# A change to a kernel

A Trainium2 kernel in raw Bass. Each change is traced through the code before it is run; then its result is given, and at the end why.

## The inputs

From the reference program:

~~~python
kernel_name = 'mk_seq_preln_d1_jaxref_r4_f49497'
_drawn_inputs = setup_inputs
def setup_inputs(seed: int=0):
    np.random.seed(seed)
    _w = jnp.asarray
    def _L0_attn_setup():
        import jax, jax.numpy as jnp
        import numpy as np
        D_MODEL = 512
        GN_EPS = 1e-05
        key = jax.random.key(seed)
        ks = jax.random.split(key, 6)
        B, T, D = (4, 512, D_MODEL)
        s = 1.0 / np.sqrt(D)
        return {'x': jax.random.normal(ks[0], (B, T, D), dtype=jnp.float32), 'Wr': jax.random.normal(ks[1], (D, D), dtype=jnp.float32) * s, 'Wk': jax.random.normal(ks[2], (D, D), dtype=jnp.float32) * s, 'Wv': jax.random.normal(ks[3], (D, D), dtype=jnp.float32) * s, 'Wo': jax.random.normal(ks[4], (D, D), dtype=jnp.float32) * s, 'decay': jnp.ones((D,), dtype=jnp.float32) * 0.99, 'gn_weight': jnp.ones((D,), dtype=jnp.float32), 'gn_bias': jnp.zeros((D,), dtype=jnp.float32)}
    _L0_attn_in = _L0_attn_setup()
    def _L0_ffn_setup():
        import jax, jax.numpy as jnp
        import numpy as np
        E = 64
        K = 4
        H = 512
        I = 384
        C = 64
        B, S = (1, 512)
        key = jax.random.key(seed)
        ks = jax.random.split(key, 8)
        sh = 1.0 / np.sqrt(H).astype(np.float32)
        si = 1.0 / np.sqrt(I).astype(np.float32)
        return {'x': jax.random.normal(ks[0], (B, S, H), jnp.float32), 'w_router': jax.random.normal(ks[1], (E, H), jnp.float32) * sh, 'w_gate': jax.random.normal(ks[2], (E, H, I), jnp.float32) * sh, 'w_up': jax.random.normal(ks[3], (E, H, I), jnp.float32) * sh, 'w_down': jax.random.normal(ks[4], (E, I, H), jnp.float32) * si, 'w_sh_gate': jax.random.normal(ks[5], (H, I), jnp.float32) * sh, 'w_sh_up': jax.random.normal(ks[6], (H, I), jnp.float32) * sh, 'w_sh_down': jax.random.normal(ks[7], (I, H), jnp.float32) * si}
    _L0_ffn_in = _L0_ffn_setup()
    _d = {'L0_attn_x': _L0_attn_in['x'], 'L0_attn_Wr': _L0_attn_in['Wr'], 'L0_attn_Wk': _L0_attn_in['Wk'], 'L0_attn_Wv': _L0_attn_in['Wv'], 'L0_attn_Wo': _L0_attn_in['Wo'], 'L0_attn_decay': _L0_attn_in['decay'], 'L0_attn_gn_weight': _L0_attn_in['gn_weight'], 'L0_attn_gn_bias': _L0_attn_in['gn_bias'], 'L0_ffn_w_router': _L0_ffn_in['w_router'], 'L0_ffn_w_gate': _L0_ffn_in['w_gate'], 'L0_ffn_w_up': _L0_ffn_in['w_up'], 'L0_ffn_w_down': _L0_ffn_in['w_down'], 'L0_ffn_w_sh_gate': _L0_ffn_in['w_sh_gate'], 'L0_ffn_w_sh_up': _L0_ffn_in['w_sh_up'], 'L0_ffn_w_sh_down': _L0_ffn_in['w_sh_down']}
    _x0 = _d['L0_attn_x']
    _d['L0_attn_x'] = jax.random.normal(jax.random.fold_in(jax.random.key(seed), 1), (2, 1024, 512), dtype=_x0.dtype)
    del _x0
    return _d
def setup_inputs(seed=0):
    import zlib
    import numpy as np
    out = dict(_drawn_inputs(seed))
    spreads = {'L0_attn_decay': (0.9900000095367432, 0.2),
     'L0_attn_gn_weight': (1.0, 0.2),
     'L0_attn_gn_bias': (0.0, 0.1)}
    factors = {}
    for name, (base, spread) in spreads.items():
        noise = np.random.default_rng([zlib.crc32(name.encode()), seed]).standard_normal(out[name].shape)
        drawn = base * np.exp(spread * noise) if base else spread * noise
        out[name] = jnp.asarray(drawn.astype(out[name].dtype))
    for name, factor in factors.items():
        out[name] = (out[name] * factor).astype(out[name].dtype)
    return out
~~~

## The kernel

This version passes the check below. Parts that the changes do not touch are left out, as marked.

~~~python
import math
from contextlib import ExitStack
import concourse.bass as bass
from concourse import mybir
F32 = mybir.dt.float32
F32R = mybir.dt.float32r
U32 = mybir.dt.uint32
I32 = mybir.dt.int32
BF16 = mybir.dt.bfloat16
F16 = mybir.dt.float16
ALU = mybir.AluOpType
ACT = mybir.ActivationFunctionType
AX = mybir.AxisListType
P = 128
SEQS, T, D = 2, 1024, 512
TOKENS = SEQS * T
KC = D // P
TILES = T // P
HALF = 512
STEPS = KC * T // HALF
E, TOPK, I, C = 64, 4, 384, 64
IC = I // P
ROW = D + E
LN_EPS = 1e-5
SENTINEL, TAKEN = -3.0e38, -3.3e38
NORMS = 2 * TILES + 1
MEMBER = 4096.0
GROUPS = E // 4
MOST = math.log(1e10)
PAIRS = E // 2
W = KC * I
SLOTS = 3
PIECES = 1
FILL = 2 * PIECES * 16
ADD = 16
LEAD = 3
TAIL = 3
SHARED = TOKENS // P - LEAD
LATE = TOKENS // P - LEAD
FIRST = 1
# ... lines 41 to 46 stand in the diff
        def sem(name):
            return ctx.enter_context(nc.semaphore(name))
        def sem2(name):
            return [sem(f"{name}{u}") for u in range(2)]
        bank = [ctx.enter_context(nc.psum_tensor(f"bank{i}", [P, 512], F32)) for i in range(8)]
        ps_r, ps_k, ps_v, ps_t = bank[0:2], bank[2:4], bank[4:6], bank[6:8]
        ps_y, ps_l, ps_mean = [ps_r[0], ps_v[0], ps_r[1], ps_v[1]], ps_k, ps_k[1]
        ps_g, ps_u, ps_xt, ps_ht, ps_d = bank[0:2], bank[2:4], bank[4], bank[5], bank[6:8]
        start = (nc.sbuf_base + 63) // 64 * 64
        top = [start]
        def room(size):
            at = top[0]
            top[0] += size
            return at
        def tile(name, shape, dt=F32, at=None):
            size = 4
            for n in shape[1:]:
                size *= n
            return nc.alloc_sbuf_tensor_at(name, shape, dt, offset=room((size + 31) // 32 * 32) if at is None else at)
        K4 = 4 * T
        ident = tile("ident", [P, P])
        ident_half = tile("ident_half", [P, P], BF16)
        mean_mat = tile("mean_mat", [P, P])
# ... lines 70 to 76 stand in the diff
        wo_at = room(2 * KC * D * 4)
        wo_hi, wo_lo = (tile(f"wo_{n}", [P, KC, D], F32R, at=wo_at + i * KC * D * 4) for i, n in enumerate(("hi", "lo")))
        row_w, row_b = tile("row_w", [P, D]), tile("row_b", [P, D])
        w_at = [room(2 * 3 * W * 4) for _ in range(2)]
        assert 3 * 2 * KC * P == 2 * W
        w_parts = tile("w_parts", [P, KC, 3, 2, KC, P], F32R, at=w_at[0])
        w_hi, w_lo = ([w_parts[:, :, i, side, :, :] for i in range(3)] for side in range(2))
        ring_at = w_at[0] + 16 * K4
        RING = 4
        ring = [tile(f"ring{i}", [P, D], at=ring_at + i * 2048) for i in range(RING)]
        assert ring_at + RING * 2048 <= top[0]
        xhi_at = room(4 * K4)
        x_at = (xhi_at, w_at[0] + 12 * K4)
        x_hi, x_lo = ([tile(f"x_{part}{h}", [P, KC, HALF], F32R, at=x_at[h] + side * 2 * K4) for h in range(2)]
                      for side, part in enumerate(("hi", "lo")))
        scale_at, inv_at, out_at = room(4 * K4), room(4 * K4), room(8 * K4)
        scale, inv = tile("scale", [P, KC, T], at=scale_at), tile("inv", [P, KC, T], at=inv_at)
        out_parts = tile("out_parts", [P, 4, 2, KC, 2 * P], F32R, at=out_at)
        def out_half(side, c, h):
            return out_parts[:, 2 * h:2 * h + 2, side, c, :]
        def out_tile(side, c, i):
# ... lines 98 to 100 left out
        raw = [tile(f"{n}_raw", [P, KC, D], at=out_at + i * 2 * K4) for i, n in enumerate(("wr", "wv", "wk", "wo"))]
# ... lines 102 to 106 left out
        row = tile("row", [P, D], at=st_at)
        pos_i = tile("pos_i", [P, T], I32, at=st_at)
        xin_at, xn_at, xw_at = room(K4), room(K4), room(K4)
        xin = [tile(f"xin{u}", [P, D], at=a) for u, a in enumerate((xin_at, xin_at + 2048, st_at + 2048))]
        xn = [tile(f"xn{u}", [P, D], at=xn_at + u * 2048) for u in range(2)]
        kv = tile("kv", [P, HALF], at=xw_at)
        x2_second = tile("x2_second", [P, TILES, D], at=inv_at)
        x2 = [ring[n % RING] for n in range(TILES)] + [x2_second[:, n, :] for n in range(TILES)]
        xw_spots = [xw_at, xw_at + 2048, vx_at, vx_at + 2048]
        xw_ring = [tile(f"xw_ring{i}", [P, D], at=a) for i, a in enumerate(xw_spots)]
        xw = [xw_ring[n % 4] for n in range(TILES)] + [tile(f"xw{n}", [P, D], at=(xin_at if n < 2 else scale_at) + n * 2048) for n in range(TILES)]
        xwT_ring = [tile(f"xwT{i}", [P, KC, P], at=a) for i, a in enumerate((rx_at, rx_at + 2048, vx_at, vx_at + 2048))]
# ... lines 119 to 155 left out
        assert 4 * ROW * 4 + W * 4 + 2 * 2048 <= 2 * KC * D * 4 + 2 * D * 4
        sg = [tile(f"sg{n}", [P, I], at=None if n < 1 else xw_at) for n in range(2)]
        guT = [tile(f"guT{n}", [P, IC, P], at=None if n < 1 else st_at + 2048) for n in range(2)]
        y, y_low = tile("y", [P, D], F32R, at=ramp_at), tile("y_low", [P, D], F32R, at=logits_at)
        ym = [tile(f"ym{u}", [P, D], at=None if u < 1 else xw_at + I * 4) for u in range(2)]
        same = [tile(f"same{u}", [P, P], F32R) for u in range(2)]
        y_whole = tile("y_whole", [P, D], at=ramp_at)
        y_last = tile("y_last", [P, D], at=logits_at)
        across = tile("across", [P, P], at=logits_at + TILES * (E + 4) * 4)
        other_tok = [tile(f"other_tok{i}", [P, n * C], F16, at=a)
                     for i, (n, a) in enumerate(((16, key_at), (8, wo_at + 2 * KC * D * 4 + 2 * D * 4 - 1024), (8, xw_at + I * 4 + 2048)))]
        last_tok = tile("last_tok", [P, P], F16, at=st_at + 2048 + I * 4)
        late_at = inv_at + (LATE - TILES) * 2048
        yS = tile("yS", [P, 3, D], at=late_at)
# ... lines 170 to 173 left out
        extra = [[tile(f"extra{k}{e}", [P, W], at=a) for e, a in enumerate(places)]
                 for k, places in enumerate(((extra_at, extra_at + W * 4), (xin_at, wo_at + 4 * ROW * 4), (vx_at, extra_at - W * 4)))]
# ... lines 176 to 178 left out
        w_sb = [tile(f"w_sb{n}", [P, 3, 2, W], at=a) for n, a in enumerate(w_at)]
# ... lines 180 to 217 left out
        def batch(j):
            k = j - FIRST
            if k == SHARED - 1:
                return k - 1, k
            return tuple(t for t in (k - 2, k - 1) if t >= 0) if 0 < k < SHARED and k % 2 else ()
        def landed(j, u):
            return (2 * j + 1 + u + sum(len(batch(b)) for b in range(j + u))) * ADD
        def added_in(t):
            return next(j for j in range(GROUPS) if t in batch(j))
        def turned_stores(i):
            return 16 * len(range(i, LATE, 4))
        def need(eng, s, v):
            if v > 0:
                eng.wait_ge(s, v)
        dec_in, vectors_in = sem("dec_in"), sem("vectors_in")
        raw_in = [sem(f"raw_in{i}") for i in range(4)]
        router_in = sem("router_in")
        sh_full = sem("sh_full")
        ident_steps = sem("ident_steps")
        const_ready = sem("const_ready")
        setup = sem("setup")
# ... lines 239 to 245 stand in the diff
        xn_ready = sem("xn_ready")
        xn_turned = sem("xn_turned")
        xhi_ready, xlo_ready = sem("xhi_ready"), sem("xlo_ready")
        r_ready, k_ready, v_ready = sem("r_ready"), sem("k_ready"), sem("v_ready")
        sig_done, vcopy_done = sem("sig_done"), sem("vcopy_done")
        rscaled, vscaled = sem("rscaled"), sem("vscaled")
        kv_done, out_done = sem("kv_done"), sem("out_done")
        dve_seq = sem("dve_seq")
        pool_seq = sem("pool_seq")
        gpart_ready = sem("gpart_ready")
        gmean_ready = sem("gmean_ready")
        stat_done = sem("stat_done")
        outhi_done, outlo_done = sem("outhi_done"), sem("outlo_done")
        row_ready = sem("row_ready")
        xrow_done = sem("xrow_done")
        y_ready = sem("y_ready")
        x2_done, xw_ready = sem("x2_done"), sem("xw_ready")
        xw_turned, xwT_ready = sem("xw_turned"), sem("xwT_ready")
        logit_ready, logit_copied = sem("logit_ready"), sem("logit_copied")
        x2_stored, xw_stored, xwT_stored = ([sem(f"{n}{i}") for i in range(4)] for n in ("x2_stored", "xw_stored", "xwT_stored"))
        mask_ready, diff_ready, wgt_ready = sem("mask_ready"), sem("diff_ready"), sem("wgt_ready")
# ... lines 267 to 283 left out
        same_ready, midx_ready, m_ready = sem2("same_ready"), sem2("midx_ready"), sem2("m_ready")
        pair_tok_ready = sem("pair_tok_ready")
        added = sem("added")
        def xin_place(n):
            if n < TILES and n not in (4, 5):
                i = n % 6
                return ring[i], ring_full[i], 16 * (n // 6 + 1)
            if n < TILES:
                return xin[n % 2], xin_full[n % 2], 16
            i, u = divmod(n - TILES, 3)
            return xin[u], xin_full[u], 16 * (i + 1 + (u < 2))
        def xc_place(n):
            i = n % RING if n < TILES else (n - TILES) // 2
            before = 2 if i < 2 else 1
            return x2[n], ring_full[i], 16 * (before + (n // RING if n < TILES else TILES // RING) + 1)
        def tile_part(x, n):
            h, i = divmod(n % TILES, TILES // 2)
            return x[h][:, :, i * P:(i + 1) * P]
        def outputs(i, c):
            return raw[i][:, :, c * P:(c + 1) * P]
        def x_bank(n):
            return (ps_t[0], ps_t[1], ps_k[1], ps_v[1])[n] if n < 4 else ps_t[n % 2 if n < TILES else 1]
# ... lines 306 to 312 stand in the diff
            def then(self, ins, apart=False):
                self.n += 1
                ins.then_inc(self.s, 1)
                self.eng.wait_ge(self.s, self.base + self.n)
                if apart:
                    self.eng.nop(nofuse=True)
        block = ctx.enter_context(nc.Block())
        @block.sync
        def _(sp):
            def load_x(n, place):
                dst, full, _ = place(n)
                sp.dma_start(dst[:, :], x[n * P:(n + 1) * P, :]).then_inc(full, 16)
            def load_matrix(p, k):
                if k < 2 and p > SLOTS:
                    sp.wait_ge((g_ready, u_ready)[k][p % 2], p // 2 - 1)
                fill_matrix(sp, p, k)
            def load_down(p):
                sp.wait_ge(d_ready[p % 2], p // 2 - 1)
                fill_matrix(sp, p, 2)
            def load_shared_tile(t):
                sp.dma_start(xS[:, t % 2, :, :].rearrange("p c t -> p (c t)"),
                             xt_dram[t]).then_inc(xS_full[t % 2], 16)
            for n in range(2):
                load_x(n, xin_place)
            for n in range(2, 4):
# ... lines 338 to 345 stand in the diff
            sp.dma_start(router_sb[:, :, :], w_router.rearrange("(p c) n -> p c n", c=KC)).then_inc(router_in, 16)
            for n in range(6, TILES + 2):
                sp.wait_ge(xn_ready, n - 6 + 1 if n < TILES else n - TILES + 5)
                load_x(n, xin_place)
            sp.wait_ge(xn_ready, TILES)
            for n in range(RING):
                load_x(n, xc_place)
            sp.wait_ge(out_done, STEPS)
            load_x(TILES + 2, xin_place)
            for n in range(RING, TILES):
                sp.wait_ge(xn_ready, TILES + n - RING + 1)
                load_x(TILES + n - 1, xin_place)
                sp.wait_ge(x2_stored[n % RING], 16)
                sp.wait_ge(xw_ready, n - RING + 1)
                load_x(n, xc_place)
            sp.wait_ge(xn_ready, 2 * TILES - 3)
            load_x(2 * TILES - 1, xin_place)
            def load_second_rows(c):
                n = TILES + 2 * c
                sp.wait_ge(vscaled, STEPS + KC + c + 1)
                sp.dma_start(x2_second[:, 2 * c:2 * c + 2, :],
# ... lines 367 to 373 left out
            for k, w in enumerate((sh_gate, sh_up, sh_down)):
# ... lines 375 to 409 left out
            for i, (p, n) in enumerate(((0, 16), (16, 8), (24, 8))):
# ... lines 411 to 429 left out
        def _(pool):
# ... lines 431 to 438 left out
            def powers(count):
                for _ in range(count):
                    n = norms[0]
                    pool.wait_ge(var_ready, n + 1)
                    pool.tensor_tensor(rstd[n % 4][:, :], var_eps[n % 4][:, :], minus_half[:, :],
                                       ALU.pow).then_inc(rstd_ready, 1)
                    norms[0] += 1
            powers(1)
            pool.memset(mean_mat[:, :], 1.0 / P)
            pool.memset(ones[:, :], 1.0).then_inc(const_ready, 1)
            powers(3)
            def low(i, c):
                pool.wait_ge(hi_ready[i], c + 1)
                pool.tensor_tensor(w_lo[i][:, c, :, :], outputs(i, c), w_hi[i][:, c, :, :].bitcast(F32),
                                   ALU.subtract).then_inc(lo_ready[i], 1)
            pool.wait_ge(xn_ready, 4)
            low(0, 0)
            low(0, 1)
            low(2, 0)
            low(2, 1)
            low(0, 2)
            low(2, 2)
# ... lines 461 to 467 stand in the diff
                t = slice(h * HALF, (h + 1) * HALF)
                pool.wait_ge(vcopy_done, s + 1)
                if b == 0:
                    pool.wait_ge(inv_made, c + 1)
                pool.tensor_tensor(v_sb[u][:, :], v_sb[u][:, :], inv[:, c, t], ALU.mult).then_inc(vscaled, 1)
                pool.wait_ge(sig_done, s + 1)
                pool.tensor_tensor(r_sb[u][:, :], r_sb[u][:, :], scale[:, c, t], ALU.mult).then_inc(rscaled, 1)
            def out_low(s):
                u, c, h = s % 2, s % KC, s % STEPS // KC
                pool.wait_ge(outhi_done, s + 1)
                pool.tensor_tensor(out_half(1, c, h), by_quarter(r_sb[u][:, :]), out_half(0, c, h).bitcast(F32),
                                   ALU.subtract).then_inc(outlo_done, 1)
            def add_row(n):
                b = n // TILES
                _, full, value = xc_place(n)
                pool.wait_ge(row_ready, b + 1)
                pool.wait_ge(full, value)
                pool.tensor_tensor(x2[n][:, :], x2[n][:, :], row[:, :], ALU.add).then_inc(xrow_done, 1)
            def mask_weights(b):
                pool.wait_ge(exp_done, b + 1)
                pool.wait_ge(mask_ready, 2 * (b + 1))
                pool.tensor_tensor(wgt[:, :, :], wgt[:, :, :], mask[:, :, :], ALU.mult).then_inc(masked, 1)
            def scale_weights(b):
                pool.wait_ge(sums_ready, b + 1)
                pool.tensor_tensor(wgt[:, :, :], wgt[:, :, :], wsum[:, :, :].to_broadcast([P, TILES, E]),
                                   ALU.mult).then_inc(wgt_ready, 1)
            def shift_x():
                u = norms[0] % 4
                i, turned = divmod(norms[0] - TILES - 2, 2)
                if i >= 2:
                    pool.wait_ge(*((xn_ready, TILES + i) if turned else (xw_ready, i - 1)))
                powers(1)
                pool.wait_ge(rstd_ready, norms[0])
                pool.tensor_tensor(shift[u][:, :], neg_mean[u][:, :], rstd[u][:, :], ALU.mult).then_inc(shift_ready, 1)
            def store_weights(b):
                pool.wait_ge(wgt_ready, b + 1)
                pool.dma_start(xw_dram[b * T:(b + 1) * T, D:ROW].rearrange("(i p) e -> p i e", p=P),
                               wgt[:, :, :]).then_inc(wgt_stored, 16)
# ... lines 506 to 512 stand in the diff
                    pool.tensor_copy(ident_half[:, :], ident[:, :])
                    pool.iota(ramp[:, :], pattern=[[-1, HALF]], base=TOKENS, channel_multiplier=0,
                              allow_small_or_imprecise_dtypes=True).then_inc(const_ready, 1)
                if s:
                    out_low(s - 1)
            out_low(STEPS - 1)
            powers(2)
            add_row(0)
            add_row(1)
            for i in range(TILES):
                shift_x()
                if i + 1 < TILES:
                    shift_x()
                if i + 2 < TILES:
                    add_row(i + 2)
            for s in range(STEPS, 2 * STEPS):
                scale_step(s)
                if s > STEPS:
                    out_low(s - 1)
                if s == STEPS + 2:
                    mask_weights(0)
# ... lines 534 to 537 left out
            powers(1)
            add_row(TILES)
            add_row(TILES + 1)
            for n in range(TILES, 2 * TILES):
                powers(1)
# ... lines 543 to 591 left out
        def _(act):
            def turned_x(n):
                act.wait_ge(xn_turned, n + 1)
                if n == TILES:
                    act.wait_ge(k_ready, STEPS)
                act.activation(tile_part(x_hi, n), x_bank(n)[:, :].rearrange("p (c t) -> p c t", c=KC),
                               ACT.Copy).then_inc(xhi_ready, 1)
            def step(s):
# ... lines 600 to 614 left out
                act.activation(v_sb[u][:, :], ps_v[u][:, :], ACT.Copy).then_inc(vcopy_done, 1)
            def out_high(s):
# ... lines 617 to 623 left out
                act.activation(out_half(0, c, h), by_quarter(r_sb[u][:, :]), ACT.Copy).then_inc(outhi_done, 1)
            def norm_x(n, m):
# ... lines 626 to 628 left out
                act.activation(xn[n % 2][:, :], xin_place(n)[0][:, :], ACT.Identity, scale=rstd[u][:, :],
                               bias=shift[u][:, :]).then_inc(xn_ready, 1)
            def norm_xw(n):
# ... lines 632 to 636 left out
                act.activation(xw[n][:, :], x2[n][:, :], ACT.Identity, scale=rstd[u][:, :],
                               bias=shift[u][:, :]).then_inc(xw_ready, 1)
            def turned_xw(n):
# ... lines 640 to 649 left out
                act.activation(xwT[n][:, :, :], ps_t[n % 2 if b else 0][:, :].rearrange("p (c t) -> p c t", c=KC),
                               ACT.Copy).then_inc(xwT_ready, 1)
            def store_residual(n):
                act.wait_ge(x2_done, n + 1)
                act.dma_start(out[n * P:(n + 1) * P, :], x2[n][:, :]).then_inc(x2_stored[n % 4], 16)
            def store_normed(n):
                act.wait_ge(xw_ready, n + 1)
                act.dma_start(xw_dram[n * P:(n + 1) * P, 0:D], xw[n][:, :]).then_inc(xw_stored[n % 4], 16)
            def store_late(t):
                act.wait_ge(yS_ready, t + 1)
                act.dma_start(out[(LATE + t) * P:(LATE + t + 1) * P, :], x2[LATE + t][:, :]).then_inc(late_stored, 16)
            def store_turned(n):
                act.wait_ge(xwT_ready, n + 1)
                act.dma_start(xt_dram[n], xwT[n][:, :, :].rearrange("p c t -> p (c t)")).then_inc(xwT_stored[n % 4], 16)
            def take_logits(n):
                act.wait_ge(logit_ready, n + 1)
                if n == TILES:
                    act.wait_ge(mask_ready, 2)
                act.activation(logits[:, n % TILES, 0:E], ps_l[n % 2][:, 0:E], ACT.Copy).then_inc(logit_copied, 1)
            def exponentials(b):
                act.wait_ge(diff_ready, 2 * (b + 1))
                act.activation(wgt[:, :, :], wgt[:, :, :], ACT.Exp).then_inc(exp_done, 1)
            def output_weights():
# ... lines 673 to 679 stand in the diff
            act.activation(dec[:, 1, :], dec[:, 0, :], ACT.Sigmoid).then_inc(setup, 1)
            def high(i, c):
                act.wait_ge(raw_in[i], 16)
                act.activation(w_hi[i][:, c, :, :], outputs(i, c), ACT.Copy).then_inc(hi_ready[i], 1)
            act.wait_ge(setup, 2)
            act.activation(dec[:, 3, :], dec[:, 2, :], ACT.Ln).then_inc(setup, 1)
            turned_x(0)
            high(0, 0)
            turned_x(1)
            turned_x(2)
            turned_x(3)
            high(1, 0)
            high(0, 1)
            high(2, 0)
            high(1, 1)
            high(2, 1)
            for c in range(2, KC):
                for i in range(3):
                    high(i, c)
            act.wait_ge(setup, 3)
            act.wait_ge(const_ready, 1)
# ... lines 701 to 718 stand in the diff
            turned_x(TILES)
            norm_x(TILES + 1, 1)
            norm_xw(0)
            for i in range(TILES):
                store_residual(i)
                store_normed(i)
                turned_xw(i)
                store_turned(i)
                if i + 1 < TILES:
                    turned_x(TILES + 1 + i)
                    norm_xw(i + 1)
                if i + 2 < TILES:
                    norm_x(TILES + 2 + i, 3 + 2 * i)
                if i:
                    take_logits(i - 1)
            take_logits(TILES - 1)
            for s in range(STEPS, 2 * STEPS):
                step(s)
                if s > STEPS:
                    out_high(s - 1)
                if s == STEPS + 1:
# ... lines 740 to 758 left out
            def turned_tokens(j, u):
                act.wait_ge(xg_turned[u], j + 1)
                need(act, u_ready[1 - u], j + u)
                act.activation(xT[:, :, :], ps_xt[:, :].rearrange("p (c t) -> p c t", c=KC),
                               ACT.Copy).then_inc(xT_ready[u], 1)
# ... lines 764 to 786 left out
            def shared_out(t):
# ... lines 788 to 793 left out
                act.activation(yS[:, t % 3, :], ps_d[1][:, :], ACT.Copy).then_inc(yS_ready, 1)
            def pair_out(j, u):
# ... lines 796 to 799 left out
                act.activation(y_to, pair_bank(j, u)[:, :], ACT.Copy, scale=wcol[j % 3][u][:, :]).then_inc(y_out[u], 1)
# ... lines 801 to 826 left out
            def shared_turn_copy(t):
                act.wait_ge(gu_turned[2], t + 1)
                need(act, d_ready[2], t)
                act.activation(guT[1][:, :, :], ps_xt[:, 0:I].rearrange("p (c t) -> p c t", c=IC),
                               ACT.Copy).then_inc(guT_ready[2], 1)
# ... lines 832 to 845 left out
        def _(dve):
# ... lines 847 to 867 left out
            def x_stats(n):
                x_tile, full, value = xin_place(n)
                dve.wait_ge(full, value)
                row_stats(x_tile, shifted=n > TILES)
            def x_norm(n):
                if n >= 4:
                    dve.wait_ge(xn_turned, n - 1)
                normalise(xin_place(n)[0], xn_place(n)).then_inc(xn_ready, 1)
# ... lines 876 to 881 left out
            def step(s):
# ... lines 883 to 885 left out
                dve.tensor_tensor(kv[:, :], ps_k[u][:, :], v_sb[u][:, :], ALU.mult).then_inc(kv_done, 1)
                dve.wait_ge(kv_done, s + 1)
                seq.then(dve.tensor_tensor_scan(state[u][:, :], ones[:, :].to_broadcast([P, HALF]), kv[:, :],
                                                0.0 if h == 0 else carry[:, c:c + 1], ALU.mult, ALU.add))
                if h == 0:
                    seq.then(dve.tensor_copy(carry[:, c:c + 1], state[u][:, HALF - 1:HALF]))
                dve.wait_ge(rscaled, s + 1)
                dve.tensor_tensor(r_sb[u][:, :], state[u][:, :], r_sb[u][:, :], ALU.mult).then_inc(out_done, 1)
                dve.wait_ge(out_done, s + 1)
                dve.bn_stats(gstats[:, s % STEPS, :], r_sb[u][:, :]).then_inc(stat_done, 1)
            def partition_mean(b):
                dve.wait_ge(stat_done, (b + 1) * STEPS)
                dve.nop(nofuse=True)
                dve.bn_aggr(gmv[:, :], gstats[:, :, :].rearrange("p a b -> p (a b)")).then_inc(gpart_ready, 1)
            def partition_variance(b):
                dve.wait_ge(gmean_ready, 2 * b + 1)
                dve.wait_ge(gpart_ready, 2 * b + 1)
                seq.then(dve.tensor_copy(gtmp[:, 0:1], ps_mean[:, 0:1]))
                seq.then(dve.tensor_tensor(gtmp[:, 1:2], gmv[:, 0:1], gtmp[:, 0:1], ALU.subtract))
                dve.scalar_tensor_tensor(out=gtmp[:, 2:3], in0=gtmp[:, 1:2], scalar=gtmp[:, 1:2], in1=gmv[:, 1:2],
                                         op0=ALU.mult, op1=ALU.add).then_inc(gpart_ready, 1)
            def sequence_variance(b):
                dve.wait_ge(gmean_ready, 2 * b + 2)
                give_variance(ps_mean[:, 1:2])
            def sequence_row(b):
# ... lines 911 to 917 stand in the diff
                dve.wait_ge(y_ready, n + 1)
                dve.wait_ge(xrow_done, n + 1)
                dve.scalar_tensor_tensor(out=x2[n][:, :], in0=ps_y[n % 4][:, :], scalar=grstd[:, :], in1=x2[n][:, :],
                                         op0=ALU.mult, op1=ALU.add).then_inc(x2_done, 1)
                dve.wait_ge(x2_done, n + 1)
                row_stats(x2[n], shifted=n < TILES)
            def second_norm(n):
                normalise(x2[n], xw[n]).then_inc(xw_ready, 1)
            def pick(b, h):
                tiles = slice(h * TILES // 2, (h + 1) * TILES // 2)
                dve.wait_ge(logit_copied, b * TILES + tiles.stop)
                for i in range(tiles.start, tiles.stop):
                    dve.max(top8[:, i, :], logits[:, i, 0:E]).then_inc(dve_seq, 1)
                    seq.n += 1
                dve.wait_ge(dve_seq, seq.n)
                seq.then(dve.tensor_copy(pick8[:, tiles, 0:TOPK], top8[:, tiles, 0:TOPK]))
                dve.wait_ge(xn_turned, 2 * TILES)
                need(dve, wgt_stored, 16 * b)
                dve.tensor_tensor(wgt[:, tiles, :], logits[:, tiles, 0:E],
                                  top8[:, tiles, 0:1].to_broadcast([P, TILES // 2, E]), ALU.subtract).then_inc(diff_ready, 1)
                dve.wait_ge(diff_ready, 2 * b + h + 1)
# ... lines 939 to 944 left out
            def make_keys(b):
                dve.wait_ge(mask_turned, 2 * (b + 1))
                dve.scalar_tensor_tensor(out=key[:, 0:HALF], in0=ps_t[0][:, :], scalar=MEMBER, in1=ramp[:, :],
# ... lines 948 to 965 left out
            x_stats(0)
            dve.wait_ge(setup, 1)
            dve.tensor_scalar(dec[:, 2, :], dec[:, 1, :], 1e-7, None, ALU.max).then_inc(setup, 1)
            for n in range(1, 4):
                x_stats(n)
                x_norm(n - 1)
            x_norm(3)
            for n in range(4):
                x_low(n)
            for c in range(KC):
                dve.wait_ge(hi_ready[1], c + 1)
                dve.tensor_tensor(w_lo[1][:, c, :, :], outputs(1, c), w_hi[1][:, c, :, :].bitcast(F32),
                                  ALU.subtract).then_inc(lo_ready[1], 1)
            dve.wait_ge(setup, 3)
            seq.then(dve.tensor_scalar(dec[:, 4, :], dec[:, 3, :], -1.0, None, ALU.mult))
            def exponents(c):
                dve.tensor_scalar(inv[:, c, :], pos_i[:, :], dec[:, 4, c:c + 1], MOST,
                                  ALU.mult, ALU.min).then_inc(power_ready, 1)
            exponents(0)
            exponents(1)
            for n in (4, 5):
                x_stats(n)
            for n in (4, 5):
                x_norm(n)
# ... lines 990 to 1010 stand in the diff
            partition_mean(0)
            x_stats(TILES)
            partition_variance(0)
            x_norm(TILES)
            sequence_variance(0)
            sequence_row(0)
            x_low(TILES)
            residual(0)
            x_stats(TILES + 1)
            for i in range(TILES):
                norms[1] += 1
                if i + 1 < TILES:
                    norms[1] += 1
                    residual(i + 1)
                    if i + 2 < TILES:
                        x_stats(TILES + 2 + i)
                if i + 1 < TILES:
                    x_low(TILES + 1 + i)
            dve.wait_ge(const_ready, 3)
            seq.then(dve.tensor_scalar(ramp[E:P, :], ramp[E:P, :], -float(HALF), None, ALU.add))
            for s in range(STEPS, 2 * STEPS):
# ... lines 1032 to 1143 left out
            def columns(j, u):
                k = D + 2 * j + u
# ... lines 1146 to 1165 left out
                if shared:
                    turn_copy(j, 1)
                    low_part(j, 0)
                else:
                    turn_copy(j, 1)
                merged_out(j, 0)
                same_tokens(j, 1)
            for j in range(GROUPS):
                group(j)
            merged_out(GROUPS - 1, 1)
        @block.tensor
        def _(pe):
            def turn_x(n):
                pe.wait_ge(xn_ready, n + 1)
                if n == 5:
                    pe.wait_ge(rows_copied, 1)
                if n >= 4:
                    pe.wait_ge(xlo_ready, n - 1 if n < TILES else n)
                for c in range(KC):
                    ins = pe.transpose(x_bank(n)[:, c * P:(c + 1) * P], chunk(xn_place(n)[:, :], c), ident[:, :])
                ins.then_inc(xn_turned, 1)
# ... lines 1187 to 1197 stand in the diff
                    pe.wait_ge(x2_done, KC + 1 + i)
                    need(pe, (sig_done, vcopy_done)[i], STEPS - 1)
                parts = []
                for k in range(KC):
                    hi, lo = w_hi[i][:, 0, k, :], w_lo[i][:, 0, k, :]
                    parts += [(hi, x_hi[0][:, k, :]), (hi, x_lo[0][:, k, :]), (lo, x_hi[0][:, k, :])]
                size = len(parts) // 2
                for n in range(half * size, (half + 1) * size):
                    w, xp = parts[n]
                    ins = pe.matmul((ps_r, ps_v)[i][0][:, :], w, xp, start=(n == 0), stop=(n == 2 * size - 1))
                if half:
                    ins.then_inc((r_ready, v_ready)[i], 1)
            def step(s):
                u, c, h = s % 2, s % KC, s % STEPS // KC
                if s == STEPS:
                    pe.wait_ge(logit_copied, TILES - 1)
                if s == STEPS + 1:
                    pe.wait_ge(x2_done, TILES)
                    pe.wait_ge(logit_copied, TILES)
                if s == 0:
                    pe.wait_ge(xhi_ready, TILES // 2)
                elif s % STEPS in (0, KC):
                    pe.wait_ge(xlo_ready, s // STEPS * TILES + (h + 1) * TILES // 2)
                for i, (ps, free, ready) in enumerate(((ps_r, sig_done, r_ready), (ps_v, vcopy_done, v_ready),
                                                       (ps_k, kv_done, k_ready))):
                    if s == STEPS and i < 2:
                        continue
                    if s < KC:
                        pe.wait_ge(hi_ready[i], s + 1)
# ... lines 1227 to 1234 stand in the diff
                        parts += [(hi, x_hi[h][:, k, :]), (hi, x_lo[h][:, k, :]), (lo, x_hi[h][:, k, :])]
                    if s == 0:
                        parts = parts[0::3] + parts[2::3] + parts[1::3]
                    for n, (w, xp) in enumerate(parts):
                        if s == 0 and n == KC:
                            pe.wait_ge(lo_ready[i], 1)
                        if s == 0 and n == 2 * KC:
                            pe.wait_ge(xlo_ready, TILES // 2)
                        ins = pe.matmul(ps[u][:, :], w, xp, start=(n == 0), stop=(n == len(parts) - 1))
                    ins.then_inc(ready, 1)
            def average(b, n):
                pe.wait_ge(gpart_ready, 2 * b + n + 1)
                pe.matmul(ps_mean[:, n:n + 1], mean_mat[:, :], gmv[:, 0:1] if n == 0 else gtmp[:, 2:3],
                          start=True, stop=True).then_inc(gmean_ready, 1)
            def project(n):
                i, b = n % TILES, n // TILES
                if i in (0, 4):
                    pe.wait_ge(outlo_done, b * STEPS + (KC if i == 0 else STEPS))
                if i < 4:
                    pe.wait_ge((sig_done, vcopy_done)[i % 2], (b + 1) * STEPS - 1 + i // 2)
                if i >= 4:
                    pe.wait_ge(x2_done, n - 3)
                parts = []
                for c in range(KC):
                    hi, lo = out_tile(0, c, i), out_tile(1, c, i)
                    parts += [(hi, wo_hi[:, c, :]), (hi, wo_lo[:, c, :]), (lo, wo_hi[:, c, :])]
                for m, (o, w) in enumerate(parts):
                    ins = pe.matmul(ps_y[n % 4][:, :], o, w, start=(m == 0), stop=(m == len(parts) - 1))
                ins.then_inc(y_ready, 1)
            def turn_xw(n):
# ... lines 1265 to 1273 left out
                for c in range(KC):
                    ins = pe.transpose(ps_t[bank_n][:, c * P:(c + 1) * P], chunk(xw[n][:, :], c), ident[:, :])
# ... lines 1276 to 1286 left out
            def turn_masks(b, h):
# ... lines 1288 to 1291 left out
                for i in range(TILES // 2):
                    ins = pe.matmul(ps_t[0][h * E:(h + 1) * E, i * P:(i + 1) * P], mask[:, h * (TILES // 2) + i, :],
# ... lines 1294 to 1311 left out
            for s in range(STEPS):
# ... lines 1313 to 1315 left out
                for n in turned_after(s):
# ... lines 1317 to 1354 left out
            def late_product(t, w, chunks=range(KC)):
                ps, ready = ((ps_g[1], g_ready[2]), (ps_u[1], u_ready[2]))[w]
                need(pe, (sg_ready, gu_ready)[w][2], t)
                for c in chunks:
                    ins = pe.matmul(ps[:, 0:I], xwT[LATE + t][:, c, :], sh_gu[w][:, c, :],
# ... lines 1360 to 1379 left out
            def turn_late(t, ps):
                pe.wait_ge(gu_ready[2], t + 1)
                need(pe, guT_ready[2], t)
                for c in range(IC):
                    ins = pe.transpose(ps[:, c * P:(c + 1) * P], sg[1][:, c * P:(c + 1) * P], ident[:, :])
# ... lines 1385 to 1399 left out
            def turn_tokens(j, u):
                pe.wait_ge(xg_full[j % 2][u], 16 * (j // 2 + 1))
                need(pe, xT_ready[1 - u], j + u)
                for c in range(KC):
                    ins = pe.transpose(ps_xt[:, c * P:(c + 1) * P], chunk(xg[j % 2][u][:, 0:D], c), ident[:, :])
# ... lines 1405 to 1444 left out
            def gate_and_up(j, u):
                pe.wait_ge(xT_ready[u], j + 1)
                for k, (ps, ready) in enumerate(((ps_g[0], g_ready[u]), (ps_u[0], u_ready[u]))):
                    weights_in(2 * j + u, k)
                    need(pe, (sg_ready, gu_ready)[k][1 - u], j + u)
                    for c in range(KC):
                        for e in range(2):
                            ins = pe.matmul(ps[e * C:(e + 1) * C, 0:I], xT[:, c, e * C:(e + 1) * C],
# ... lines 1453 to 1511 left out
def kernel(**inputs):
# ... lines 1513 to 1518 left out
    for name in _ARGS:
# ... lines 1520 to 1526 left out
        args.append(nc.dram_tensor(f"in_{name}", a.shape, _mybir.dt.from_np(a.dtype), kind="ExternalInput").ap())
    shape = inputs["L0_attn_x"].shape
    out = nc.dram_tensor("out_dram", (shape[0] * shape[1], shape[2]), F32, kind="ExternalOutput").ap()
# ... lines 1530 to 1532 left out
~~~

## The check

Each version is built for the chip and then run in the instruction-level simulator with its race detector on. The run must end, and the outputs must be finite and agree with the reference within bounds. A version can fail by a data race, a semaphore race, a deadlock, NaN or inf, wrong values, a read of memory that it has not written, or a refusal by the build. The simulator fills memory that was never written with NaN and refuses most reads of bytes that still belong to an earlier tile.

## Change 1, to the kernel above

~~~diff
--- before.py
+++ after.py
@@ -41,6 +41,7 @@
 def moe_block(nc, x, wr, wk, wv, wo, decay, gn_w, gn_b, w_router, w_gate, w_up, w_down,
               sh_gate, sh_up, sh_down, out):
     xw_dram = nc.dram_tensor("xw_dram", [TOKENS, ROW], F32, kind="Internal").ap()
+    rows_dram = nc.dram_tensor("rows_dram", [2, D], F32, kind="Internal").ap()
     xt_dram = nc.dram_tensor("xt_dram", [TOKENS // P, P, D], F32, kind="Internal").ap()
     tok_dram = nc.dram_tensor("tok_dram", [E, C], F16, kind="Internal").ap()
     with ExitStack() as ctx:
@@ -70,7 +71,7 @@
         ones = tile("ones", [P, 1])
         minus_half = tile("minus_half", [P, 1])
         dec = tile("dec", [P, 5, KC])
-        gnw_sb, gnb_sb = tile("gnw_sb", [P, KC]), tile("gnb_sb", [P, KC])
+        vectors = tile("vectors", [P, 2, KC])
         ramp_at = room(HALF * 4)
         ramp = tile("ramp", [P, HALF], at=ramp_at)
         router_sb = tile("router_sb", [P, KC, E])
@@ -239,7 +240,7 @@
         power_ready, inv_made = sem("power_ready"), sem("inv_made")
         hi_ready, lo_ready = ([sem(f"{n}_ready_{m}") for m in "rvk"] for n in ("hi", "lo"))
         wo_hi_ready, wo_lo_ready = sem("wo_hi_ready"), sem("wo_lo_ready")
-        rows_ready, rows_copied = sem("rows_ready"), sem("rows_copied")
+        rows_ready, rows_copied, rows_stored, rows_in = sem("rows_ready"), sem("rows_copied"), sem("rows_stored"), sem("rows_in")
         xin_full, ring_full = [sem(f"xin_full{u}") for u in range(3)], [sem(f"ring_full{i}") for i in range(RING)]
         var_ready, rstd_ready = sem("var_ready"), sem("rstd_ready")
         shift_ready = sem("shift_ready")
@@ -306,7 +307,7 @@
         def xn_place(n):
             return xw_ring[n - 2] if n in (2, 3) else xn[n % 2]
         def turned_after(s):
-            return {0: (4,), 1: (5,), 2: (6, 7)}.get(s, ())
+            return {1: (4, 5), 2: (6, 7)}.get(s, ())
         class Steps:
             def __init__(self, eng, s):
                 self.eng, self.s, self.base, self.n = eng, s, 0, 0
@@ -338,8 +339,8 @@
                 load_x(n, xin_place)
             for i, w in enumerate((wr, wv, wk)):
                 sp.dma_start(raw[i][:, :, :], w.rearrange("(p c) n -> p c n", c=KC)).then_inc(raw_in[i], 16)
-            sp.dma_start(gnw_sb[:, :], gn_w.rearrange("(c p) -> p c", p=P), allow_slow_non_contiguous=True).then_inc(vectors_in, 16)
-            sp.dma_start(gnb_sb[:, :], gn_b.rearrange("(c p) -> p c", p=P), allow_slow_non_contiguous=True).then_inc(vectors_in, 16)
+            sp.dma_start(vectors[:, 0, :], gn_w.rearrange("(c p) -> p c", p=P), allow_slow_non_contiguous=True).then_inc(vectors_in, 16)
+            sp.dma_start(vectors[:, 1, :], gn_b.rearrange("(c p) -> p c", p=P), allow_slow_non_contiguous=True).then_inc(vectors_in, 16)
             sp.dma_start(raw[3][:, :, :], wo.rearrange("(c p) n -> p c n", p=P)).then_inc(raw_in[3], 16)
             for n in range(4, 6):
                 load_x(n, xin_place)
@@ -461,7 +462,7 @@
             powers(2)
             low(0, 3)
             low(2, 3)
-            powers(1)
+            powers(2)
             def scale_step(s):
                 u, b, c = s % 2, s // STEPS, s % KC
                 h = s % STEPS // KC
@@ -506,7 +507,6 @@
             for s in range(STEPS):
                 scale_step(s)
                 if s == 1:
-                    powers(1)
                     pool.memset(logits[:, :, E:], SENTINEL)
                     pool.memset(pick8[:, :, TOPK:], SENTINEL)
                     pool.wait_ge(ident_steps, 2)
@@ -673,7 +673,7 @@
                 act.wait_ge(vectors_in, 16 * 2)
                 act.wait_ge(raw_in[3], 16)
                 for c in range(KC):
-                    act.activation(wo_hi[:, c, :], raw[3][:, c, :], ACT.Copy, scale=gnw_sb[:, c:c + 1]).then_inc(wo_hi_ready, 1)
+                    act.activation(wo_hi[:, c, :], raw[3][:, c, :], ACT.Copy, scale=vectors[:, 0, c:c + 1]).then_inc(wo_hi_ready, 1)
             act.dma_start(dec[:, 0, :], decay.rearrange("(c p) -> p c", p=P),
                           allow_slow_non_contiguous=True).then_inc(dec_in, 16)
             act.wait_ge(dec_in, 16)
@@ -701,18 +701,26 @@
             for c in range(KC):
                 act.activation(scale[:, c, :], pos_i[:, :], ACT.Exp, scale=dec[:, 3, c:c + 1]).then_inc(setup, 1)
             act.wait_ge(rows_ready, 1)
-            act.activation(row_w[:, :], ps_t[1][:, :], ACT.Copy).then_inc(rows_copied, 1)
+            act.activation(row_b[0:2, :], ps_t[1][0:2, :], ACT.Copy).then_inc(rows_copied, 1)
             for c in range(KC):
                 act.wait_ge(power_ready, c + 1)
                 act.activation(inv[:, c, :], inv[:, c, :], ACT.Exp).then_inc(inv_made, 1)
-            act.wait_ge(rows_ready, 2)
-            act.activation(row_b[:, :], ps_k[1][:, :], ACT.Copy).then_inc(rows_copied, 1)
+            act.wait_ge(rows_copied, 1)
+            act.dma_start(rows_dram, row_b[0:2, :]).then_inc(rows_stored, 16)
             for s in range(STEPS):
                 step(s)
+                if s == 1:
+                    for n in turned_after(s):
+                        turned_x(n)
                 if s:
                     out_high(s - 1)
-                for n in turned_after(s):
-                    turned_x(n)
+                if s == 2:
+                    for n in turned_after(s):
+                        turned_x(n)
+                if s == 3:
+                    act.wait_ge(rows_stored, 16)
+                    for r, rows_of_all in enumerate((row_w, row_b)):
+                        act.dma_start(rows_of_all[:, :], rows_dram[r:r + 1, :].to_broadcast([P, D])).then_inc(rows_in, 16)
                 if s == 0:
                     output_weights()
             out_high(STEPS - 1)
@@ -911,7 +919,7 @@
                 seq.then(dve.tensor_copy(grstd[:, :], take_power()[:, :]))
                 seq.then(dve.tensor_tensor(grow[:, :], gtmp[:, 0:1], grstd[:, :], ALU.mult))
                 if b == 0:
-                    dve.wait_ge(rows_copied, 2)
+                    dve.wait_ge(rows_in, 16 * 2)
                 seq.then(dve.tensor_scalar(row[:, :], row_w[:, :], grow[:, :], None, ALU.mult))
                 dve.tensor_tensor(row[:, :], row_b[:, :], row[:, :], ALU.subtract).then_inc(row_ready, 1)
             def residual(n):
@@ -990,21 +998,21 @@
             exponents(2)
             exponents(3)
             x_stats(6)
+            x_stats(7)
             x_norm(6)
+            x_norm(7)
             dve.wait_ge(const_ready, 2)
             for s in range(STEPS):
                 if s in (3, 4):
                     for c in (2 * s - 6, 2 * s - 5):
                         dve.wait_ge(wo_hi_ready, c + 1)
-                        dve.scalar_tensor_tensor(out=wo_lo[:, c, :], in0=raw[3][:, c, :], scalar=gnw_sb[:, c:c + 1],
+                        dve.scalar_tensor_tensor(out=wo_lo[:, c, :], in0=raw[3][:, c, :], scalar=vectors[:, 0, c:c + 1],
                                                  in1=wo_hi[:, c, :].bitcast(F32), op0=ALU.mult,
                                                  op1=ALU.subtract).then_inc(wo_lo_ready, 1)
                 step(s)
                 if s == 0:
-                    x_stats(7)
                     x_low(4)
                     x_low(5)
-                    x_norm(7)
                 elif s == 2:
                     x_low(6)
                     x_low(7)
@@ -1187,11 +1195,10 @@
             def output_rows():
                 pe.wait_ge(vectors_in, 16 * 2)
                 pe.wait_ge(raw_in[3], 16)
-                for ps, vector in ((ps_t[1], gnw_sb), (ps_k[1], gnb_sb)):
-                    for c in range(KC):
-                        ins = pe.matmul(ps[:, :], vector[:, c:c + 1].to_broadcast([P, P]), raw[3][:, c, :],
-                                        start=(c == 0), stop=(c == KC - 1))
-                    ins.then_inc(rows_ready, 1)
+                for c in range(KC):
+                    ins = pe.matmul(ps_t[1][0:2, :], vectors[:, :, c], raw[3][:, c, :],
+                                    start=(c == 0), stop=(c == KC - 1))
+                ins.then_inc(rows_ready, 1)
             def first_of_second(i, half):
                 if half == 0:
                     pe.wait_ge(xlo_ready, TILES + TILES // 2)
@@ -1227,8 +1234,6 @@
                     if 0 < s < KC:
                         pe.wait_ge(lo_ready[i], s + 1)
                     need(pe, free, s - 1)
-                    if s == 1 and i == 2:
-                        pe.wait_ge(rows_copied, 2)
                     parts = []
                     for k in range(KC):
                         hi, lo = w_hi[i][:, c, k, :], w_lo[i][:, c, k, :]
~~~

### Trace

1. The hunks in order.
   - `rows_dram` [2, D] is added.
   - `vectors` [P, 2, KC] replaces `gnw_sb` and `gnb_sb`.
   - Semaphores `rows_stored` and `rows_in` are added.
   - `turned_after` goes from {0:(4,),1:(5,),2:(6,7)} to {1:(4,5),2:(6,7)}.
   - SP loads fill `vectors`.
   - Pool has `powers(2)` before its loop, and none at s == 1.
   - `wo_hi` takes its scale from `vectors[:, 0, ...]`.
   - ACT copies two rows of `ps_t[1]` to `row_b[0:2]`, stores them, and broadcasts them back at s == 3. Its `turned_x` calls move.
   - DVE waits on `rows_in` 32, and `x_stats(7)` and `x_norm(7)` move before its loop.
   - PE's `output_rows` is one chain into `ps_t[1][0:2]`, and the `rows_copied` 2 wait of step 1 goes.

2. Space and names. `vectors` takes 32 bytes where two tiles took 16 bytes each, padded to 32. The total falls by 32 and later offsets stay multiples of 32. Both columns are loaded with +16 on `vectors_in`, and readers wait for 32. DVE's scalar read of `vectors` in `wo_lo` follows `wo_hi_ready`, which ACT raises only after its own wait on `vectors_in`.

3. The new matmul. `vectors[:, :, c]` is a [128, 2] stationary operand, element step KC = 4 floats, partition from dim 0. The moving operand `raw[3][:, c, :]` is [128, 512]. The output is [2, 512] fp32, one bank, starting at partition 0. Row 0 sums gn_w·Wo over p and c, row 1 sums gn_b·Wo. Both rows belong to one accumulation group with start at c == 0, so no second group clears the bits. The previous code computed the same sums replicated over 128 partitions. Values agree.

4. Does `ps_t[1]` still have its guards? ACT waits `rows_ready` 1, reads only partitions 0:2, and raises `rows_copied` to 1. The next writer is `turn_x(5)`, since `x_bank(5)` is `ps_t[1]`, and it keeps `pe.wait_ge(rows_copied, 1)`. The exact call site of `output_rows` is left out, but its first bank is the same as before, so its relation to `turn_x(1)` readers is unchanged. The `rows_copied` 2 wait protected `ps_k[1]`, which rows no longer use. Tile 2's use of `ps_k[1]` and tile 3's of `ps_v[1]` are closed by PE step 0, which waits `xhi_ready` 4 and `xlo_ready` 4.

5. The DRAM round trip. ACT issues a copy to `row_b[0:2]`, waits `rows_copied` 1, then starts the store. A DMA after an engine write needs completion, and that wait supplies it. At s == 3 ACT waits `rows_stored` 16, then starts two broadcasts. The Trainium skill's DMA page says a DMA that reads what another wrote must wait on the first one's full semaphore; this is that wait. It also closes the overwrite of `row_b[0:2]` while the store reads it. The second broadcast writes `row_b` and reads only DRAM.

6. Do two DMAs on one semaphore make an ambiguous wait? DVE waits for `rows_in` 32, the full sum of both, so partial completions cannot meet it. `sequence_row(0)` comes after all 8 steps, and the broadcasts are at ACT s == 3, so they are issued before it. The source `rows_dram[r:r + 1, :].to_broadcast([P, D])` repeats a row; the same page allows a source to repeat. Destination elements are each named once.

7. Norm counts. Old Pool: 1+3+2+1+1 = 8. New: 1+3+2+2 = 8. The last `powers(2)` waits `var_ready` 7 and 8. DVE runs `x_stats(6)` and `x_stats(7)` before `x_norm(6)`, so it reaches both with no dependence on Pool's loop. The input of tile 7 is `ring[1]`, value 16·(1+1) = 32; SP loads it after `xn_ready` 2. Slots by n % 4 are 2 and 3, last used by norms 2 and 3, finished before. The pair (4, 5) has the same shape with slots 0 and 1.

8. Could `x_norm(7)` before the loop deadlock? It waits `xn_turned` 6, so `turn_x(5)`. PE reaches that after step 1. In step 1 `need(pe, free, 0)` waits for nothing; the rest is `hi_ready` and `lo_ready` 2, made before the loops: DVE makes `lo_ready[1]` ahead of tile 4, Pool makes the others before its final `powers(2)`. `turn_x(4)` waits `xn_ready` 5 and `xlo_ready` 3; `turn_x(5)` waits `xn_ready` 6, `rows_copied` 1 and `xlo_ready` 4. All come without DVE step 0. PE step 2 then needs `kv_done` 1, made by DVE after `x_norm(7)`. No cycle.

9. `xn` overwrites: `x_norm(6)` writes `xn[0]` after `xn_turned` 5 (tile 4 turned); `x_norm(7)` writes `xn[1]` after 6 (tile 5 turned). Closed.

10. ACT order. At s == 1 it runs `step(1)`, `turned_x(4)`, `turned_x(5)`, then `out_high(0)`. `turned_x` needs `xn_turned` 5 and 6, given in step 8. Then DVE's `x_low(4)` and `x_low(5)` after step 0 can proceed; `x_low`'s own waits are left out and unchanged. Could ACT `step(1)` wait for DVE step 1, stuck behind `x_low(4)`? Its waits are left out; buffer 1 is in its first use there, so nothing printed demands that. `out_high(0)` needs DVE step 0, which does not need `x_low`.

11. At s == 2, PE step 2 needs `sig_done`, `vcopy_done` and `kv_done` 1. PE then turns tiles 6 and 7, waiting `xlo_ready` 5 and 6, so the low parts of tiles 4 and 5 have left `ps_t[0]` and `ps_t[1]`. ACT runs `out_high(1)` first, fed by DVE step 1, then `turned_x(6)` and `turned_x(7)`. DVE takes `x_low(6)` and `x_low(7)` after step 2. PE step 4 waits `xlo_ready` 8. At s == 3 ACT waits only for a store already issued. The last steps are as before.

12. `raw[3]` at `out_at + 6·K4` is overwritten by `out_half` from s = 4 on. PE's row reads finished before ACT passed `rows_ready` 1, and DVE's `wo_lo` reads sit at s = 3 and 4, ahead of its `out_done` 5. Closed.

13. No fault was found. The riskiest new access is the broadcast into `row_b` over the bytes the store reads, closed by `act.wait_ge(rows_stored, 16)`; next is the earlier `x_norm(7)`, closed because PE step 1 waits for nothing from DVE's loop. The forecast is that the version passes, with a residue for left-out waits in ACT `step`.

Verdict before the run: it passes the check (chance of passing: 88 in 100).

### Result

The version passed the check.

## Why change 1 passed

A near version failed with a data race:

~~~text
RaceCondition: Single-core race (core 0)
WRITE(row_85) without proper synchronization with prior op READ(pos_i_86) which is DVE instruction #28, but this WRITE is only synchronized with DVE instructions through #22.
Prior Instruction I-2274 : DVE TensorScalarPtr out=[dt.float32@inv_72_set+1024:[[4096, 128], [1, 1024]]] in=[dt.int32@pos_i_86_set:[[1024, 128], [1, 1024]], dt.float32@dec_54_set+17:[[20, 128], [1, 1]], 23.025850929940457] op0=AluOpType.mult reverse0=False op1=AluOpType.min reverse1=False apply_transpose=False is_tensor_scalar_addr=False is_scalar_tensor_tensor=False is_tensor_tensor_scan=False negate_second_output=False  update:S[power_ready]++1
[cut]
~~~

From that version to this one:

~~~diff
--- before.py
+++ after.py
@@ -702,10 +702,10 @@
                 act.activation(scale[:, c, :], pos_i[:, :], ACT.Exp, scale=dec[:, 3, c:c + 1]).then_inc(setup, 1)
             act.wait_ge(rows_ready, 1)
-            act.activation(row[0:2, :], ps_t[1][0:2, :], ACT.Copy).then_inc(rows_copied, 1)
+            act.activation(row_b[0:2, :], ps_t[1][0:2, :], ACT.Copy).then_inc(rows_copied, 1)
             for c in range(KC):
                 act.wait_ge(power_ready, c + 1)
                 act.activation(inv[:, c, :], inv[:, c, :], ACT.Exp).then_inc(inv_made, 1)
             act.wait_ge(rows_copied, 1)
-            act.dma_start(rows_dram, row[0:2, :]).then_inc(rows_stored, 16)
+            act.dma_start(rows_dram, row_b[0:2, :]).then_inc(rows_stored, 16)
             for s in range(STEPS):
                 step(s)
~~~

The easiest place to break was where the two computed rows wait before the DRAM round trip. `row` and `pos_i` are both placed `at=st_at`. DVE's `exponents(c)` reads `pos_i` for `inv[:, c, :]`, while ACT makes its copy right after `act.wait_ge(rows_ready, 1)`, a PE signal, and before its `power_ready` waits. ACT's earlier waits do not cover `exponents(1)`.

The near version copied into `row[0:2, :]`. Its message names `WRITE(row_85)` against `READ(pos_i_86)`. The reader writes `inv` at +1024 and takes `dec` at +17, which is `dec[:, 4, 1]`, so it is `exponents(1)`. It is DVE #28, and the write was ordered only through #22. The writing instruction is cut from the message, but the two versions differ in only one write to `row`, the ACT copy, and the version without it passes, so the ACT copy is the writer.

This version writes `row_b[0:2, :]`. `row_b` is made by `tile("row_b", [P, D])` without `at`, so it lies outside the bytes at `st_at` and has no printed early reader. The late tile `other_tok[1]` is placed over its last 1024 bytes, but only for later use. Its first DVE reader is in `sequence_row`, behind `dve.wait_ge(rows_in, 16 * 2)`. The store from it waits `rows_copied` 1, and the broadcast over it waits `rows_stored` 16. The deciding rule, an unordered write over bytes another engine still reads, comes from the message; the shared address comes from the code.

On a chip. No chip run of this version is shown, and a pass in the simulator leaves that open.

The trace in hindsight. The forecast was right. Step 5 decided most of it: it closed the store, the reload and the overwrite of `row_b[0:2]` by `rows_copied` 1 and `rows_stored` 16. It did not ask whether the scratch bytes share an address with a live tile, which is what failed in the near version. Step 13 therefore ranks the reload over `row_b` as the riskiest access and omits the copy's placement. Steps 7 to 9 recount correctly: 8 powers before and after, ring value 32 for tile 7, `xn_turned` 5 and 6. Steps 4, 10 and 13 leaned on left-out lines (the `output_rows` call site and ACT `step`); the pass settles those doubts for the simulator.

To carry over. When a change parks a temporary in an existing tile, look up that tile's `at=` address and check that the new write is ordered after every earlier reader and writer of the tiles sharing it, as well as the tile's own earlier readers and writers.
